# A change to a kernel

A Trainium2 kernel in raw Bass. Each change is traced through the code before it is run; then its result is given, and at the end why.

## The inputs

From the reference program:

~~~python
kernel_name = 'mk_flamingo_gated_d1_seqx_r4_29f8eb'
~~~

The reference program's inputs, by name, type and shape:

~~~text
x: float32 [4, 512, 256]
ctx_1024: float32 [4, 512, 256]
g_xattn: float32 [1]
g_ffn: float32 [1]
L0_xattn_Wq: float32 [256, 256]
L0_xattn_bq: float32 [256]
L0_xattn_Wk: float32 [256, 256]
L0_xattn_bk: float32 [256]
L0_xattn_Wv: float32 [256, 256]
L0_xattn_bv: float32 [256]
L0_xattn_Wo: float32 [256, 256]
L0_xattn_bo: float32 [256]
L0_ffn_router_w: float32 [8, 256]
L0_ffn_router_b: float32 [8]
L0_ffn_expert_w: float32 [8, 256, 256]
L0_ffn_expert_b: float32 [8, 256]
~~~

## The kernel

This version passes the check below. Parts that the changes do not touch are left out, as marked.

~~~python
from contextlib import ExitStack
import numpy as np
import concourse.bass as bass
from concourse import mybir
P = 128
B, L, D = 4, 512, 256
H, DK = 16, 16
E = 8
S = L // P
C = D // P
G = 4
J = 64
HC = P // DK
ROWS = B * H
PAIR = 2 * H
TILES = 2 * S
BLOCKS = TILES + E - 1
PAIRS = (BLOCKS + 1) // 2
RING = 3
TOPK = 6
EPS = 1e-5
F32 = mybir.dt.float32
# ... lines 23 to 25 left out
ALU = mybir.AluOpType
ACT = mybir.ActivationFunctionType
AX_X = mybir.AxisListType.X
SMALL = dict(hones=HC, crow=P, idn=P, order=E, parts=2, rb=E, gates=2, bias=D, rw=C * E, eb=D)
TABLES = dict(before=P, ones=P, step=E, lower=E * E, number=BLOCKS)
PER_ROUND = dict(
    stats_ok=S, aggr_ok=S, var_ok=1, ln_ok=1, rs_ok=1, newton_ok=4, xn_ok=S, half_ok=1, xc_ok=3,
    chalf_ok=1, cc_ok=3, xspec_done=C, cspec_done=C, xhi_ok=C, xlo_ok=C, chi_ok=C, clo_ok=C,
    q_done=C, k_done=C, k_ok=C, m_ok=3 * C, prod0_ok=2, prod_ok=1, sum_done=1, v_done=C, v_ok=C,
    wspec_done=C, n_ok=3 * C, vp0_ok=2, vp_ok=1, y_done=2, y_ok=2, even_done=1, odd_done=1, res1_ok=2, res2_ok=2,
    stats2_ok=S, aggr2_ok=S, var2_ok=1, ln2_ok=1, rs2_ok=1, newton2_ok=4, xn2_ok=S,
    turned_done=C, t_ok=C, logit_done=1, ebias_done=S, bias_ok=S,
# ... lines 38 to 41 left out
    cspec_ok=1, corr_done=1, corr_ok=1, top_ok=1, topi_ok=1, lasti_ok=1, wmax_ok=1, exp_ok=1, keep1_ok=1, keep2_ok=1,
    keep3_ok=1, wsum_ok=1, wr_ok=1, w_ok=1, wt_done=1, wt_ok=1, whalf_ok=1, wc_ok=3, wf_done=1, wfhi_ok=1, wflo_ok=1)
ONCE = """table_in small_in wqk_in wvo_in inv_in cnt_in pick_in ew_in gate_ok cleared tables_in scattered0 scattered1 out_done tables_ok whi_ok wlo_ok pick_ok
    ewhi_ok ewlo_ok ebhi_ok eblo_ok ebpart_ok eb_ok zero_ok""".split()
def after(name, r, k=None):
    n = PER_ROUND[name]
    return r * n + (n if k is None else k)
# ... lines 49 to 52 left out
    def angle(times, freqs):
        return 2 * np.pi * ((times[:, None] * freqs[None, :]) % L) / L
# ... lines 55 to 77 left out
def build(nc, x, ctx, wqk, wvo, ew, fwd_table, inv_table, small_in, counts, head_pick, sort_tables, out):
    es = ExitStack()
    with es:
        def sb(name, shape, dt=F32):
            return es.enter_context(nc.sbuf_tensor(name, shape, dt))
        bank = [es.enter_context(nc.psum_tensor(f"bank{n}", [P, 512], F32)) for n in range(8)]
        x_spec_ps = bank[0:2]
        c_spec_ps = [bank[2:4], bank[6:8], bank[0:2], bank[0:2]]
        q_ps = bank[2:4]
        k_ps = v_ps = bank[4:6]
        corr_spec_ps = bank[6]
        corr_ps = bank[7]
        wt_ps = bank[7]
        wf_ps = bank[7]
        wspec_ps = bank[0:2]
        y_ps = [bank[2:4], bank[4:6]] * 2
        even_ps = [bank[2], bank[4]] * 2
        odd_ps = [bank[3], bank[5]] * 2
        turned_ps = bank[6]
        logit_ps = bank[7][:, 0:TILES * E]
        rank_ps = bank[7][:, P:P + (TILES + 1) * E]
        mt_ps = bank[0][:, 0:2 * P]
        ebias_ps = bank[0:2]
        block_ps = [bank[n] for n in (2, 3, 6)]
        expert_ps = [bank[n] for n in (4, 5, 7)]
        fwd = sb("fwd", [P, 6 * P])
        inv = sb("inv", [P, G, L])
# ... lines 105 to 195 left out
        gathered = [[es.enter_context(nc.semaphore(f"gathered{r}_{t}")) for t in range(TILES)] for r in range(2)]
        sorted_x = [nc.dram_tensor(f"sorted_x{r}", (BLOCKS * P, D), F32, kind="Internal").ap() for r in range(2)]
        sorted_y = [nc.dram_tensor(f"sorted_y{r}", (BLOCKS * P, D), F32, kind="Internal").ap() for r in range(2)]
        s = {n: es.enter_context(nc.semaphore(n)) for n in (*PER_ROUND, *ONCE)}
        x_in = [es.enter_context(nc.semaphore(f"x_in{b}")) for b in range(B)]
        c_in = [es.enter_context(nc.semaphore(f"c_in{b}")) for b in range(B)]
        block = es.enter_context(nc.Block())
        def wait(eng, name, r, k=None):
            if after(name, r, k) > 0:
                eng.wait_ge(s[name], after(name, r, k))
        def f32(t):
            return t.bitcast(F32)
        @block.sync
        def _(sp):
            def load_x(b):
                sp.dma_start(x_sb[:, b], x[b].rearrange("(s p) d -> p s d", p=P)).then_inc(x_in[b], 16)
            def load_context(b):
                wait(sp, "cc_ok", b - 2)
                sp.dma_start(ctx_sb[:, b % 2], ctx[b].rearrange("(s p) d -> p s d", p=P)).then_inc(c_in[b], 16)
# ... lines 215 to 253 left out
            def context(b):
                p = b % 2
                pool.wait_ge(c_in[b], 16)
                wait(pool, "cspec_done", b - 2)
                pool.tensor_tensor(cc[:, p, 2:4], ctx_sb[:, p, 0:2], ctx_sb[:, p, 2:4], ALU.subtract).then_inc(s["cc_ok"], 1)
                pool.tensor_tensor(chalf[:, :, :], ctx_sb[:, p, 0:2], ctx_sb[:, p, 2:4], ALU.add).then_inc(s["chalf_ok"], 1)
                wait(pool, "chalf_ok", b)
                pool.tensor_tensor(cc[:, p, 0], chalf[:, 0], chalf[:, 1], ALU.add).then_inc(s["cc_ok"], 1)
                pool.tensor_tensor(cc[:, p, 1], chalf[:, 0], chalf[:, 1], ALU.subtract).then_inc(s["cc_ok"], 1)
                wait(pool, "cc_ok", b)
            def weights_low(n):
                pool.wait_ge(s["whi_ok"], n + 1)
                pool.tensor_tensor(w_lo[:, n], w_raw[:, n], f32(w_hi[:, n]), ALU.subtract).then_inc(s["wlo_ok"], 1)
            def spectra(m):
                return m.rearrange("p c g r j -> p (c g) r j")
            def real(b, a, done, op):
                a, o = spectra(a[:, :, :, :, :]), spectra(prod[:, b % 2])
                pool.tensor_tensor(o[:, :, 0], a[:, :, 0], a[:, :, 1], op).then_inc(s[done], 1)
            def ends(b, done):
                pool.tensor_copy(prod[:, b % 2, :, 0, :, 0], m1[:, :, 0, :, 0]).then_inc(s[done], 1)
            def correlate(b):
                wait(pool, "sum_done", b - 2)
                wait(pool, "m_ok", b)
                real(b, m1, "prod0_ok", ALU.add)
                m, o = spectra(m2[:, :, :, :, :]), spectra(prod[:, b % 2])
                pool.tensor_tensor(o[:, :, 1], m[:, :, 1], m[:, :, 0], ALU.subtract).then_inc(s["prod0_ok"], 1)
                wait(pool, "prod0_ok", b)
                ends(b, "prod_ok")
            def convolve(b):
                wait(pool, "sum_done", B - 1) if b < 2 else wait(pool, "y_done", b - 2)
                wait(pool, "n_ok", b)
                real(b, m1, "vp0_ok", ALU.subtract)
                wait(pool, "vp0_ok", b)
                ends(b, "vp_ok")
            def scatter(r):
                pool.wait_ge(s["cleared"], 32)
                wait(pool, "index_ok", r)
                for t in range(TILES):
                    wait(pool, "xn2_ok", 2 * r + t // S)
                    pool.indirect_dma_start(sorted_x[r], bass.IndirectOffsetOnAxis(index[:, r, t:t + 1], 0),
                                            xn2[2 * r + t // S][:, t % S], None).then_inc(s[f"scattered{r}"], 16)
            def gather(r):
                for k in range(4):
                    wait(pool, f"stored{k}", r)
                for t in range(TILES):
                    pool.indirect_dma_start(yg[r][t], None, sorted_y[r],
                                            bass.IndirectOffsetOnAxis(index[:, r, t:t + 1], 0)).then_inc(gathered[r][t], 16)
# ... lines 301 to 322 left out
            def log_root(b, var_ok, ln_ok, rs_ok):
                wait(act, var_ok, b)
                act.activation(root[:, b % 2, 1], root[:, b % 2, 0], ACT.Ln).then_inc(s[ln_ok], 1)
                wait(act, ln_ok, b)
                act.activation(root[:, b % 2, 2], root[:, b % 2, 1], ACT.Exp, scale=-0.5).then_inc(s[rs_ok], 1)
            def normalise(p, dst, src, done, tiles=range(S)):
                for t in tiles:
                    act.activation(dst(t), src(t), ACT.Identity, bias=root[:, p, 4, t:t + 1], scale=root[:, p, 3, t:t + 1]).then_inc(s[done], 1)
            def normalise_x(b):
                wait(act, "newton_ok", b)
                wait(act, "xc_ok", b - 1)
                normalise(b % 2, lambda t: xn[:, t], lambda t: x_sb[:, b, t], "xn_ok", range(2 if b < 2 else S))
            def normalise_tokens(b):
                wait(act, "newton2_ok", b)
                normalise(b % 2, lambda t: xn2[b][:, t], lambda t: x_sb[:, b, t], "xn2_ok")
            def split_weight(n):
                act.copy(w_hi[:, n], w_raw[:, n]).then_inc(s["whi_ok"], 1)
            def split_experts(ks):
                for k in ks:
                    act.copy(ew_hi[:, k], ew_raw[:, k]).then_inc(s["ewhi_ok"], 1)
            def x_spectrum(b):
                wait(act, "q_done", b - 2)
                for c in range(C):
                    wait(act, "xspec_done", b, c + 1)
                    act.copy(x_hi[:, b % 2, c], x_spec_ps[c][:, :]).then_inc(s["xhi_ok"], 1)
            def c_spectrum(b):
                for c in range(C):
                    wait(act, "cspec_done", b, c + 1)
                    act.copy(c_hi[:, b, c], c_spec_ps[b][c][:, :]).then_inc(s["chi_ok"], 1)
            def k_out(b):
                wait(act, "m_ok", b - 1)
                for c in range(C):
                    wait(act, "k_done", b, c + 1)
                    act.copy(k_sb[:, c], k_ps[c][:, :]).then_inc(s["k_ok"], 1)
            def v_out(b):
                for c in range(C):
                    wait(act, "v_done", b, c + 1)
                    act.copy(v_sb[:, b, c], v_ps[c][:, :]).then_inc(s["v_ok"], 1)
            def exponentials(r):
                wait(act, "top_ok", r)
                act.mul(last[:, 1:2], top[:, 0:1], -1.0 / DK).then_inc(s["wmax_ok"], 1)
                wait(act, "wmax_ok", r)
                act.activation(ex, corr, ACT.Exp, bias=last[:, 1:2], scale=1.0 / DK).then_inc(s["exp_ok"], 1)
            def weights_out(r):
                wait(act, "wf_done", r)
                wait(act, "wspec_done", 2 * r - 1)
                act.copy(wf_hi[:, :], wf_ps[0:PAIR, :]).then_inc(s["wfhi_ok"], 1)
            def y_out(b):
                wait(act, "odd_done", b - 2)
                wait(act, "cc_ok", B - 1)
                for h in range(2):
                    wait(act, "y_done", b, h + 1)
                    act.copy(y_sb[:, b % 2, 2 * h:2 * h + 2], y_ps[b][h][:, :].rearrange("p (g d) -> p g d", g=2)).then_inc(s["y_ok"], 1)
            def tokens_out(b):
                wait(act, "m_ok", B - 1)
                wait(act, "w_ok", 1)
                wait(act, "logit_done", b - 2)
                for c in range(C):
                    wait(act, "turned_done", b, c + 1)
                    act.copy(t_sb[b % 2][:, c], turned_ps[:, :]).then_inc(s["t_ok"], 1)
            def tables_out():
                act.wait_ge(s["tables_in"], 16)
                act.copy(counters, tables[:, 0:2 * P].rearrange("p (k m) -> p k m", k=2)).then_inc(s["tables_ok"], 1)
            def router(b):
                wait(act, "shift_ok", b)
                act.activation(lg[:, 2], lg[:, 1], ACT.Exp).then_inc(s["prob_ok"], 1)
            def masks_out(r):
                wait(act, "mt_done", r)
                wait(act, "ebias_done", 2 * r - 1)
                act.copy(mt[:, :, :], mt_ps.rearrange("p (b t) -> p b t", b=2)).then_inc(s["mt_ok"], 1)
            def blocks_out(r, k):
                wait(act, "block_turned", r, k + 1)
                wait(act, "block_done", r, k - 3) if k >= 4 else wait(act, "block_done", r - 1, PAIRS - 3 + k)
                n = min(2, BLOCKS - 2 * k) * D
                act.copy(b_hi[:, k % 4, 0:n], block_ps[k % RING][:, 0:n]).then_inc(s["bhi_ok"], 1)
            def products_out(r, k):
                wait(act, "block_done", r, k + 1)
                wait(act, f"stored{k % 4}", r, 16) if k >= 4 else wait(act, f"stored{k}", r - 1)
                n = min(2, BLOCKS - 2 * k)
                act.copy(ys[:, k % 4, 0:n * D], expert_ps[k % RING][:, 0:n * D]).then_inc(s["y_out_ok"], 1)
                wait(act, "y_out_ok", r, k + 1)
                act.dma_start(sorted_y[r][2 * k * P:(2 * k + n) * P].rearrange("(n p) d -> p n d", p=P),
                              ys[:, k % 4, 0:n * D].rearrange("p (n d) -> p n d", n=n)).then_inc(s[f"stored{k % 4}"], 16)
# ... lines 406 to 479 left out
        def _(dve):
            def variances(src, b, stats_ok, aggr_ok, var_ok):
                for t in range(S):
                    dve.bn_stats(stats[:, t], src(t)).then_inc(s[stats_ok], 1)
                wait(dve, stats_ok, b)
                for t in range(S):
                    dve.bn_aggr(mv[:, b % 2, t], stats[:, t]).then_inc(s[aggr_ok], 1)
                wait(dve, aggr_ok, b)
                dve.tensor_scalar(root[:, b % 2, 0], mv[:, b % 2, :, 1], EPS, None, ALU.add).then_inc(s[var_ok], 1)
            def roots(b, rs_ok, newton_ok):
                wait(dve, rs_ok, b)
                steps = root[:, b % 2]
                dve.scalar_tensor_tensor(steps[:, 1], steps[:, 2], -0.5, steps[:, 2], ALU.mult, ALU.mult).then_inc(s[newton_ok], 1)
                wait(dve, newton_ok, b, 1)
                dve.tensor_tensor(steps[:, 1], steps[:, 1], steps[:, 0], ALU.mult).then_inc(s[newton_ok], 1)
                wait(dve, newton_ok, b, 2)
                dve.scalar_tensor_tensor(steps[:, 3], steps[:, 1], 1.5, steps[:, 2], ALU.add, ALU.mult).then_inc(s[newton_ok], 1)
                wait(dve, newton_ok, b, 3)
                dve.scalar_tensor_tensor(steps[:, 4], mv[:, b % 2, :, 0], -1.0, steps[:, 3], ALU.mult, ALU.mult).then_inc(s[newton_ok], 1)
            def x_statistics(b):
                dve.wait_ge(x_in[b], 16)
                wait(dve, "xn_ok", b - 2)
                variances(lambda t: x_sb[:, b, t], b, "stats_ok", "aggr_ok", "var_ok")
            def x_roots(b):
                roots(b, "rs_ok", "newton_ok")
                if b < 2:
                    wait(dve, "newton_ok", b)
                    for t in range(2, S):
                        dve.tensor_scalar(xn[:, t], x_sb[:, b, t], mv[:, b, t, 0:1], root[:, b, 3, t:t + 1],
                                          ALU.subtract, ALU.mult).then_inc(s["xn_ok"], 1)
            def x_combinations(b):
                p = b % 2
                wait(dve, "xspec_done", b - 2)
                wait(dve, "xn_ok", b)
                dve.tensor_tensor(half[:, :, :], xn[:, 0:2], xn[:, 2:4], ALU.add).then_inc(s["half_ok"], 1)
                dve.tensor_tensor(xc[:, p, 2:4], xn[:, 0:2], xn[:, 2:4], ALU.subtract).then_inc(s["xc_ok"], 1)
                wait(dve, "half_ok", b)
                dve.tensor_tensor(xc[:, p, 0], half[:, 0], half[:, 1], ALU.add).then_inc(s["xc_ok"], 1)
                dve.tensor_tensor(xc[:, p, 1], half[:, 0], half[:, 1], ALU.subtract).then_inc(s["xc_ok"], 1)
                wait(dve, "xc_ok", b)
            def x_low(b):
                for c in range(C):
                    wait(dve, "xhi_ok", b, c + 1)
                    dve.tensor_tensor(x_lo[:, b % 2, c], x_spec_ps[c][:, :], f32(x_hi[:, b % 2, c]), ALU.subtract).then_inc(s["xlo_ok"], 1)
            def c_low(b):
                for c in range(C):
                    wait(dve, "chi_ok", b, c + 1)
                    dve.tensor_tensor(c_lo[:, b, c], c_spec_ps[b][c][:, :], f32(c_hi[:, b, c]), ALU.subtract).then_inc(s["clo_ok"], 1)
            def products(c, a_ps, k, done):
                a = a_ps[:, :].rearrange("p (g r j) -> p g r j", g=G, r=2)
                k = k.rearrange("p (g r j) -> p g r j", g=G, r=2)
                dve.tensor_tensor(m1[:, c], a, k, ALU.mult).then_inc(s[done], 1)
                dve.tensor_tensor(m2[:, c, :, 0], a[:, :, 0], k[:, :, 1], ALU.mult).then_inc(s[done], 1)
                dve.tensor_tensor(m2[:, c, :, 1], a[:, :, 1], k[:, :, 0], ALU.mult).then_inc(s[done], 1)
            def correlate(b):
                wait(dve, "prod_ok", b - 1)
                for c in range(C):
                    wait(dve, "k_ok", b, c + 1)
                    wait(dve, "q_done", b, c + 1)
                    products(c, q_ps[c], k_sb[:, c], "m_ok")
# ... lines 540 to 553 left out
            def split_experts(ks):
                for k in ks:
                    dve.wait_ge(s["ewhi_ok"], k + 1)
                    dve.tensor_tensor(ew_lo[:, k], ew_raw[:, k], f32(ew_hi[:, k]), ALU.subtract).then_inc(s["ewlo_ok"], 1)
            def correlation_spectra(r):
                wait(dve, "sum_done", 2 * r + 1)
                wait(dve, "w_ok", r - 1)
                dve.tensor_copy(corr_spec, corr_spec_ps[:, 0:G * ROWS].rearrange("p (g r) -> p g r", g=G)
                                [:, :, r * PAIR:(r + 1) * PAIR]).then_inc(s["cspec_ok"], 1)
            def rank(r):
# ... lines 564 to 587 left out
            def weight_combinations(r):
                wait(dve, "wt_done", r)
                dve.tensor_copy(wt, wt_ps[:, 0:S * PAIR].rearrange("p (s r) -> p s r", s=S)).then_inc(s["wt_ok"], 1)
                wait(dve, "wt_ok", r)
                dve.tensor_tensor(whalf, wt[:, 0:2], wt[:, 2:4], ALU.add).then_inc(s["whalf_ok"], 1)
                dve.tensor_tensor(wc[:, 2:4], wt[:, 0:2], wt[:, 2:4], ALU.subtract).then_inc(s["wc_ok"], 1)
                wait(dve, "whalf_ok", r)
                dve.tensor_tensor(wc[:, 0], whalf[:, 0], whalf[:, 1], ALU.add).then_inc(s["wc_ok"], 1)
                dve.tensor_tensor(wc[:, 1], whalf[:, 0], whalf[:, 1], ALU.subtract).then_inc(s["wc_ok"], 1)
                wait(dve, "wc_ok", r)
            def weights_low(r):
                wait(dve, "wfhi_ok", r)
                wait(dve, "wspec_done", 2 * r - 1)
                dve.tensor_tensor(wf_lo[:, :], wf_ps[0:PAIR, :], f32(wf_hi[:, :]), ALU.subtract).then_inc(s["wflo_ok"], 1)
            def split_biases():
                dve.wait_ge(s["ebhi_ok"], 1)
                dve.tensor_tensor(eb_lo, eb_raw, f32(eb_sb[:, :]), ALU.subtract).then_inc(s["eblo_ok"], 1)
                dve.wait_ge(s["eblo_ok"], 1)
                dve.tensor_scalar(eb_lo, eb_lo, parts[:, 1:2], None, ALU.mult).then_inc(s["ebpart_ok"], 1)
                dve.wait_ge(s["ebpart_ok"], 1)
                dve.scalar_tensor_tensor(eb_sb[:, :], f32(eb_sb[:, :]), parts[:, 0:1], eb_lo, ALU.mult, ALU.add).then_inc(s["eb_ok"], 1)
            def residual(b):
                wait(dve, "even_done", b)
                dve.wait_ge(s["gate_ok"], 2)
                for n in range(2):
                    dve.scalar_tensor_tensor(x_sb[:, b, 2 * n:2 * n + 2], even_ps[b][:, :].rearrange("p (s d) -> p s d", s=2), tg[:, 0:1],
                                             x_sb[:, b, 2 * n:2 * n + 2], ALU.mult, ALU.add).then_inc(s["res1_ok"], 1)
                wait(dve, "res1_ok", b)
                wait(dve, "odd_done", b)
                for n, k in ((0, 0), (1, 2)):
                    dve.scalar_tensor_tensor(x_sb[:, b, 2 * n:2 * n + 2], odd_ps[b][:, :].rearrange("p (s d) -> p s d", s=2), tg[:, k:k + 1],
                                             x_sb[:, b, 2 * n:2 * n + 2], ALU.mult, ALU.add).then_inc(s["res2_ok"], 1)
            def token_variances(b):
                wait(dve, "res2_ok", b)
                wait(dve, "xn_ok", B - 1)
                wait(dve, "xn2_ok", b - 2)
                variances(lambda t: x_sb[:, b, t], b, "stats2_ok", "aggr2_ok", "var2_ok")
            def router(r):
                def wide(t):
                    return t.unsqueeze(2).to_broadcast([P, TILES, E])
# ... lines 628 to 635 left out
                dve.scalar_tensor_tensor(lg[:, 3], lg[:, 1], 0.0, order.unsqueeze(1).to_broadcast([P, TILES, E]),
                                         ALU.is_equal, ALU.mult).then_inc(s["first_ok"], 1)
                wait(dve, "first_ok", r)
                dve.tensor_reduce(col[:, 3], lg[:, 3], AX_X, ALU.max).then_inc(s["big_ok"], 1)
                wait(dve, "big_ok", r)
                dve.wait_ge(s["tables_ok"], 1)
                wait(dve, "rank_done", r - 1)
                dve.tensor_tensor(chosen.rearrange("p (t e) -> p t e", e=E), lg[:, 3], wide(col[:, 3]), ALU.is_equal).then_inc(s["mask_ok"], 1)
                dve.wait_ge(s["zero_ok"], 2)
                for k in range(2):
                    dve.tensor_tensor(mask.rearrange("p b s e -> p (b s) e")[:, r * TILES:(r + 1) * TILES, k * E:(k + 1) * E],
                                      lg[:, 3], wide(col[:, 3]), ALU.is_equal).then_inc(s["mask_ok"], 1)
            def probabilities(r):
                wait(dve, "prob_ok", r)
                dve.tensor_reduce(col[:, 1], lg[:, 2], AX_X, ALU.add).then_inc(s["psum_ok"], 1)
                wait(dve, "psum_ok", r)
                dve.reciprocal(col[:, 2], col[:, 1]).then_inc(s["rden_ok"], 1)
                wait(dve, "rden_ok", r)
                dve.tensor_scalar(cw[:, 2 * r:2 * r + 2].rearrange("p b s -> p (b s)"), col[:, 2], tg[:, 1:2], None, ALU.mult).then_inc(s["cw_ok"], 1)
            def slots(r):
                def square(t, axis):
                    return t.unsqueeze(axis).to_broadcast([P, E, E])
                n = rank_sb[:, TILES * E:]
                cells = grid[:, 0:E * E].rearrange("p (a e) -> p a e", a=E)
                owners = grid.rearrange("p (n e) -> p n e", n=BLOCKS)
                taken = mask.rearrange("p b s e -> p (b s) e")[:, r * TILES:(r + 1) * TILES, 0:E]
                wait(dve, "mask_ok", r)
                wait(dve, "rank_done", r)
                dve.tensor_copy(rank_sb, rank_ps).then_inc(s["slot_ok"], 1)
                wait(dve, "slot_ok", r, 1)
                dve.tensor_tensor(cells, square(n, 2), square(table["step"], 1), ALU.is_gt).then_inc(s["slot_ok"], 1)
                wait(dve, "slot_ok", r, 2)
                dve.tensor_reduce(nblocks[:, 0], cells, AX_X, ALU.add).then_inc(s["slot_ok"], 1)
                wait(dve, "slot_ok", r, 3)
                dve.tensor_tensor(cells, square(nblocks[:, 0], 1), table["lower"].rearrange("p (a e) -> p a e", a=E), ALU.mult).then_inc(s["slot_ok"], 1)
                wait(dve, "slot_ok", r, 4)
                dve.tensor_reduce(nblocks[:, 1], cells, AX_X, ALU.add).then_inc(s["slot_ok"], 1)
                wait(dve, "slot_ok", r, 5)
                dve.scalar_tensor_tensor(cells, square(nblocks[:, 1], 1), float(P), rank_sb[:, 0:TILES * E].rearrange("p (t e) -> p t e", t=TILES),
                                         ALU.mult, ALU.add).then_inc(s["slot_ok"], 1)
                dve.tensor_tensor(nblocks[:, 2], nblocks[:, 1], nblocks[:, 0], ALU.add).then_inc(s["slot_ok"], 1)
                wait(dve, "slot_ok", r, 7)
                dve.tensor_tensor(cells, cells, taken, ALU.mult).then_inc(s["slot_ok"], 1)
                wait(dve, "slot_ok", r, 8)
                dve.tensor_reduce(slot[:, :], cells, AX_X, ALU.add).then_inc(s["slot_ok"], 1)
                wait(dve, "slot_ok", r, 9)
                dve.tensor_copy(index[:, r], slot[:, :]).then_inc(s["index_ok"], 1)
                dve.tensor_tensor(owners, nblocks[:, 2].unsqueeze(1).to_broadcast([P, BLOCKS, E]),
                                  table["number"].unsqueeze(2).to_broadcast([P, BLOCKS, E]), ALU.is_le).then_inc(s["slot_ok"], 1)
                wait(dve, "slot_ok", r, 10)
                dve.tensor_reduce(whose[:, :], owners, AX_X, ALU.add).then_inc(s["owner_ok"], 1)
                wait(dve, "owner_ok", r)
                dve.tensor_scalar(whose_int[:, r, 0:BLOCKS], whose[:, :], float(E - 1), None, ALU.min).then_inc(s["expert_ok"], 1)
            def biases(b):
                wait(dve, "cw_ok", b // 2)
                for t in range(S):
                    wait(dve, "ebias_done", b, t // 2 * 2 + 2)
                    dve.scalar_tensor_tensor(x_sb[:, b, t], ebias_ps[t // 2][:, t % 2 * D:t % 2 * D + D], cw[:, b, t:t + 1],
                                             x_sb[:, b, t], ALU.mult, ALU.add).then_inc(s["bias_ok"], 1)
            def blocks_low(r, k):
                wait(dve, "bhi_ok", r, k + 1)
                n = min(2, BLOCKS - 2 * k) * D
                dve.tensor_tensor(b_lo[:, k % 4, 0:n], block_ps[k % RING][:, 0:n], f32(b_hi[:, k % 4, 0:n]), ALU.subtract).then_inc(s["blo_ok"], 1)
            def add_products(r):
                for t in range(TILES):
                    b = 2 * r + t // S
                    wait(dve, "bias_ok", b, t % S + 1)
                    dve.wait_ge(gathered[r][t], 16)
                    dve.scalar_tensor_tensor(x_sb[:, b, t % S], yg[r][t], cw[:, b, t % S:t % S + 1], x_sb[:, b, t % S],
                                             ALU.mult, ALU.add).then_inc(s["sum_ok"], 1)
            x_statistics(0)
            x_roots(0)
            x_combinations(0)
            x_statistics(1)
            x_roots(1)
            x_statistics(2)
            x_combinations(1)
            x_low(0)
            x_roots(2)
            c_low(0)
            x_low(1)
            x_combinations(2)
            c_low(1)
            x_statistics(3)
            correlate(0)
            x_roots(3)
            split_experts(range(0, 2))
            x_low(2)
            x_combinations(3)
            c_low(2)
            split_experts(range(2, 4))
            correlate(1)
            split_experts(range(4, C * E // 2))
            x_low(3)
            c_low(3)
            correlation_spectra(0)
            rank(0)
            correlate(2)
            weight_combinations(0)
            split_biases()
            correlate(3)
            weights_low(0)
            convolve(0)
            correlation_spectra(1)
            convolve(1)
            rank(1)
            weight_combinations(1)
            residual(0)
            weights_low(1)
            token_variances(0)
            roots(0, "rs2_ok", "newton2_ok")
            convolve(2)
            residual(1)
            token_variances(1)
            convolve(3)
            roots(1, "rs2_ok", "newton2_ok")
            residual(2)
            token_variances(2)
            roots(2, "rs2_ok", "newton2_ok")
            router(0)
            residual(3)
            token_variances(3)
            slots(0)
            roots(3, "rs2_ok", "newton2_ok")
            probabilities(0)
            biases(0)
            router(1)
            biases(1)
            slots(1)
            probabilities(1)
            for k in range(PAIRS):
                blocks_low(0, k)
                if k == 3:
                    biases(2)
                if k == 6:
                    biases(3)
            for k in range(PAIRS):
                blocks_low(1, k)
            add_products(0)
            add_products(1)
        @block.tensor
        def _(pe):
            matmul = nc.tensor.matmul
            def keep_clock(ps, n):
                for _ in range(n):
                    matmul(ps[:, 0:P], zero[:, :], zero[:, :], start=True, stop=True)
            def transform(ps, rows, part, done):
                matmul(ps[0:rows, 2 * P:], part(2), fwd[:, 2 * P:4 * P], start=True, stop=False)
                matmul(ps[0:rows, 2 * P:], part(3), fwd[:, 4 * P:6 * P], start=False, stop=True)
                matmul(ps[0:rows, 0:P], part(0), fwd[:, 0:P], start=True, stop=True)
                matmul(ps[0:rows, P:2 * P], part(1), fwd[:, P:2 * P], start=True, stop=True).then_inc(s[done], 1)
            def project(ps, n, m, hi, lo, hi_ok, lo_ok, b, done):
                cols = slice(m * P, (m + 1) * P)
                for c in range(C):
                    wait(pe, hi_ok, b, c + 1)
                    matmul(ps[:, :], w_hi[:, n, c, cols], hi[:, c], start=(c == 0), stop=False)
                for c in range(C):
                    matmul(ps[:, :], w_lo[:, n, c, cols], hi[:, c], start=False, stop=False)
                for c in range(C):
                    wait(pe, lo_ok, b, c + 1)
                    matmul(ps[:, :], w_hi[:, n, c, cols], lo[:, c], start=False, stop=False)
                row = slice(32 * n, 32 * n + 1)
                matmul(ps[:, 0:2], bias[row, cols], crow[row, 0:2], start=False, stop=True).then_inc(s[done], 1)
            def x_spectrum(b):
                wait(pe, "xc_ok", b)
                for c in range(C):
                    wait(pe, "xlo_ok", b - 1, c + 1) if b < 3 else wait(pe, "clo_ok", b - 1, c + 1)
                    transform(x_spec_ps[c], P, lambda k: xc[:, b % 2, k, c * P:(c + 1) * P], "xspec_done")
            def c_spectrum(b):
                wait(pe, "cc_ok", b)
                for c in range(C):
                    if b >= 2:
                        wait(pe, "xlo_ok", b, c + 1)
                    transform(c_spec_ps[b][c], P, lambda k: cc[:, b % 2, k, c * P:(c + 1) * P], "cspec_done")
            def k_spectrum(b):
                for m in range(C):
                    if b >= 1:
                        wait(pe, "k_ok", b - 1, m + 1)
                    if b >= 2:
                        wait(pe, "v_ok", b - 2, m + 1)
                    project(k_ps[m], 1, m, c_hi[:, b], c_lo[:, b], "chi_ok", "clo_ok", b, "k_done")
            def q_spectrum(b):
                for m in range(C):
                    wait(pe, "clo_ok", 0, m + 1) if b == 0 else wait(pe, "m_ok", b - 1, 3 * m + 3)
                    project(q_ps[m], 0, m, x_hi[:, b % 2], x_lo[:, b % 2], "xhi_ok", "xlo_ok", b, "q_done")
            def v_spectrum(b):
                for m in range(C):
                    wait(pe, "k_ok", (1, 2, 3, 3)[b], m + 1)
                    wait(pe, "v_ok", b - 1, m + 1)
                    project(v_ps[m], 2, m, c_hi[:, b], c_lo[:, b], "chi_ok", "clo_ok", b, "v_done")
            def head_sums(b):
                wait(pe, "prod_ok", b)
                wait(pe, "clo_ok", 1)
                if b == 2:
                    wait(pe, "cspec_ok", 0)
                for c in range(C):
                    for g in range(G):
                        col = g * ROWS + b * H + c * HC
                        mm = matmul(corr_spec_ps[:, col:col + HC], prod[:, b % 2, c, g].rearrange("p r j -> p (r j)"), hones,
                                    start=True, stop=True)
                mm.then_inc(s["sum_done"], 1)
            def correlations(r):
                pe.wait_ge(s["inv_in"], 16)
                wait(pe, "cspec_ok", r)
                wait(pe, "wflo_ok", r - 1)
                for g in range(G):
                    mm = matmul(corr_ps[0:PAIR, :], corr_spec[:, g], inv[:, g], start=(g == 0), stop=(g == G - 1))
                mm.then_inc(s["corr_done"], 1)
            def turn_weights(r):
                wait(pe, "w_ok", r)
                for q in range(S):
                    mm = nc.tensor.transpose(wt_ps[:, q * PAIR:(q + 1) * PAIR], w_sb[:, q * P:(q + 1) * P], idn[0:PAIR, 0:PAIR])
                mm.then_inc(s["wt_done"], 1)
            def weight_spectrum(r):
                wait(pe, "wc_ok", r)
                transform(wf_ps, PAIR, lambda k: wc[:, k], "wf_done")
            def spread_weights(b):
                pe.wait_ge(s["pick_ok"], 1)
                wait(pe, "wflo_ok", b // 2)
                for c in range(C):
                    wait(pe, "n_ok", b - 1, 3 * c + 3)
                    matmul(wspec_ps[c][:, :], pick[:, b % 2, c], wf_hi[:, :], start=True, stop=False)
                    matmul(wspec_ps[c][:, :], pick[:, b % 2, c], wf_lo[:, :], start=False, stop=True).then_inc(s["wspec_done"], 1)
            def output_spectrum(b):
                wait(pe, "vp_ok", b)
                for h in range(2):
                    if b == 1:
                        wait(pe, "v_ok", B - 1, h + 1)
                    elif b >= 2:
                        wait(pe, ("res1_ok", "res2_ok")[h], b - 2)
                    for g in (2 * h, 2 * h + 1):
                        ps = y_ps[b][h][:, g % 2 * D:g % 2 * D + D]
                        for c in range(C):
                            mm = matmul(ps, prod[:, b % 2, c, g].rearrange("p r j -> p (r j)"), w_raw[:, 3, c],
                                        start=(c == 0), stop=(g > 0 and c == C - 1))
                        if g == 0:
                            mm = matmul(ps, crow[96:97, :], bias[96:97, :], start=False, stop=True)
                    mm.then_inc(s["y_done"], 1)
            def back_to_time(b):
                for h, (ps, done) in enumerate(((even_ps[b], "even_done"), (odd_ps[b], "odd_done"))):
                    wait(pe, "y_ok", b, h + 1)
                    for n in range(2):
                        for g in (2 * h, 2 * h + 1):
                            mm = matmul(ps[:, n * D:(n + 1) * D], inv[:, g, n * P:(n + 1) * P], y_sb[:, b % 2, g],
                                        start=(g == 2 * h), stop=(g == 2 * h + 1))
                    mm.then_inc(s[done], 1)
            def turn_tokens(b, c):
                wait(pe, "xn2_ok", b)
                wait(pe, "t_ok", b, c) if c else wait(pe, "t_ok", b - 1)
                for t in range(S):
                    mm = nc.tensor.transpose(turned_ps[:, t * P:(t + 1) * P], xn2[b][:, t, c * P:(c + 1) * P], idn)
                mm.then_inc(s["turned_done"], 1)
            def logits(b):
                wait(pe, "wflo_ok", 1)
                if b == 2:
                    wait(pe, "lg_ok", 0)
                    wait(pe, "slot_ok", 0, 1)
                wait(pe, "t_ok", b)
                for t in range(S):
                    col = (b % 2 * S + t) * E
                    for c in range(C):
                        mm = matmul(logit_ps[:, col:col + E], t_sb[b % 2][:, c, t * P:(t + 1) * P], rw_raw[:, c], start=(c == 0), stop=(c == C - 1))
                mm.then_inc(s["logit_done"], 1)
            def ranks(r):
                ps = rank_ps.rearrange("p (t e) -> p t e", e=E)
                marks = chosen.rearrange("p (t e) -> p t e", e=E)
                wait(pe, "mask_ok", r, 1)
                matmul(rank_ps, zero[:, :], tables[:, 0:(TILES + 1) * E], start=True, stop=False)
                matmul(ps[:, 0:TILES], counters[:, 0], marks, start=False, stop=False)
                for t in range(TILES):
                    mm = matmul(ps[:, t + 1:], counters[:, 1], marks[:, t].unsqueeze(1).to_broadcast([P, TILES - t, E]),
                                start=False, stop=(t == TILES - 1))
                mm.then_inc(s["rank_done"], 1)
            def turn_masks(r):
                wait(pe, "n_ok", B - 1)
                wait(pe, "bias_ok", 2 * r - 1)
                wait(pe, "mask_ok", r)
                for n in range(2):
                    mm = nc.tensor.transpose(mt_ps[:, n * P:(n + 1) * P], mask[:, 2 * r + n].rearrange("p s e -> p (s e)"), idn)
                mm.then_inc(s["mt_done"], 1)
            def expert_biases(b):
                wait(pe, "bias_ok", b - 1)
                wait(pe, "mt_ok", b // 2)
                pe.wait_ge(s["eb_ok"], 1)
                for t in range(S):
                    rows = slice(32 * t, 32 * t + 32)
                    if t % 2:
                        wait(pe, "ebias_done", b, t)
                    matmul(ebias_ps[t // 2][:, t % 2 * D:t % 2 * D + D], mt[rows, b % 2], eb_sb[rows, :], start=True, stop=True).then_inc(s["ebias_done"], 1)
            def experts_of_blocks(r):
                wait(pe, "expert_ok", r)
                _, whose = nc.values_load_multi_w_load_instructions(whose_int[0:1, r, 0:BLOCKS], engines=[pe.engine], min_val=0, max_val=E - 1,
                                                                    skip_runtime_bounds_check_because="a minimum bounds it")
                return whose
            def turn_blocks(r, k):
                if k >= RING:
                    wait(pe, "blo_ok", r, k - RING + 1)
                else:
                    wait(pe, "res2_ok", 2)
                    wait(pe, "t_ok", B - 1)
                    wait(pe, "blo_ok", r - 1)
                for n in range(2 * k, min(2 * k + 2, BLOCKS)):
                    wait(pe, f"xs_in{n // 4 % 2}", r, 16 * (n // 8 + 1))
                    for c in range(C):
                        mm = nc.tensor.transpose(block_ps[k % RING][:, (n % 2 * C + c) * P:(n % 2 * C + c + 1) * P],
                                                 xs[:, n % 8, c * P:(c + 1) * P], idn)
                mm.then_inc(s["block_turned"], 1)
            def experts(r, k, whose):
                wait(pe, "bhi_ok", r, k + 1)
                wait(pe, "blo_ok", r, k + 1)
                wait(pe, "y_out_ok", r, k - 2) if k >= RING else wait(pe, "y_out_ok", r - 1)
                if r == 0 and k < RING:
                    wait(pe, "res2_ok", 3)
                    wait(pe, "slot_ok", 1, 1)
                for n in range(2 * k, min(2 * k + 2, BLOCKS)):
                    def part(t, c):
                        return t[:, k % 4, (n % 2 * C + c) * P:(n % 2 * C + c + 1) * P]
                    def weight(w, c):
                        w = w[:, :, :].rearrange("p k (e d) -> p (k e) d", d=D)
                        return w[:, bass.ds(whose[n] + c * E, 1)].rearrange("p a d -> p (a d)")
                    terms = [(part(a, c), weight(w, c)) for c in range(C) for a, w in ((b_hi, ew_hi), (b_hi, ew_lo), (b_lo, ew_hi))]
                    for i, (a, w) in enumerate(terms):
                        mm = matmul(expert_ps[k % RING][:, n % 2 * D:n % 2 * D + D], a, w, start=(i == 0), stop=(i == len(terms) - 1))
                mm.then_inc(s["block_done"], 1)
            pe.wait_ge(s["zero_ok"], 1)
            keep_clock(bank[7], 24)
            pe.wait_ge(s["table_in"], 16)
            x_spectrum(0)
            c_spectrum(0)
            keep_clock(bank[7], 10)
            x_spectrum(1)
            pe.wait_ge(s["small_in"], 16)
            pe.wait_ge(s["wlo_ok"], 2)
            k_spectrum(0)
            c_spectrum(1)
            q_spectrum(0)
            x_spectrum(2)
            k_spectrum(1)
            c_spectrum(2)
            q_spectrum(1)
            x_spectrum(3)
            head_sums(0)
            pe.wait_ge(s["ewlo_ok"], C * E // 2)
            pe.wait_ge(s["wlo_ok"], 3)
            v_spectrum(0)
            c_spectrum(3)
            head_sums(1)
            k_spectrum(2)
            correlations(0)
            q_spectrum(2)
            v_spectrum(1)
            turn_weights(0)
            k_spectrum(3)
            q_spectrum(3)
            weight_spectrum(0)
            head_sums(2)
            spread_weights(0)
            v_spectrum(2)
            head_sums(3)
            spread_weights(1)
            correlations(1)
            v_spectrum(3)
            output_spectrum(0)
            turn_weights(1)
            back_to_time(0)
            weight_spectrum(1)
            output_spectrum(1)
            spread_weights(2)
            back_to_time(1)
            turn_tokens(0, 0)
            turn_tokens(0, 1)
            spread_weights(3)
            output_spectrum(2)
            logits(0)
            back_to_time(2)
            output_spectrum(3)
            turn_tokens(1, 0)
            back_to_time(3)
            turn_tokens(1, 1)
            logits(1)
            turn_tokens(2, 0)
            ranks(0)
            turn_tokens(2, 1)
            turn_masks(0)
            expert_biases(0)
            logits(2)
            turn_tokens(3, 0)
            turn_tokens(3, 1)
            logits(3)
            expert_biases(1)
            whose = [experts_of_blocks(0)]
            ranks(1)
            turn_masks(1)
            for r in range(2):
                turn_blocks(r, 0)
                turn_blocks(r, 1)
                for k in range(PAIRS):
                    if k + 2 < PAIRS:
                        turn_blocks(r, k + 2)
                    experts(r, k, whose[r])
                    if r == 0 and k == 1:
                        expert_biases(2)
                    if r == 0 and k == 4:
                        expert_biases(3)
                if r == 0:
                    whose.append(experts_of_blocks(1))
_INS = ("x", "ctx", "wqk", "wvo", "ew", "fwd_table", "inv_table", "small_in", "counts", "head_pick", "sort_tables")
def kernel(x, ctx_1024, g_xattn, g_ffn, L0_xattn_Wq, L0_xattn_bq, L0_xattn_Wk, L0_xattn_bk, L0_xattn_Wv, L0_xattn_bv,
           L0_xattn_Wo, L0_xattn_bo, L0_ffn_router_w, L0_ffn_router_b, L0_ffn_expert_w, L0_ffn_expert_b):
    import concourse.bacc as _bacc
    from concourse.bass_utils import run_bass_kernel_spmd as _run
    def turned(w):
        w = np.asarray(w)
        return w.T.reshape(C, P, w.shape[0]).transpose(1, 0, 2)
    fwd_table, inv_table = dft_tables()
    experts = np.asarray(L0_ffn_expert_w).transpose(2, 0, 1).reshape(C, P, E, D).transpose(1, 0, 2, 3).reshape(P, C * E // 2, 2 * D)
    wqk, wvo = (np.stack([turned(a), turned(b)], 1) for a, b in ((L0_xattn_Wq, L0_xattn_Wk), (L0_xattn_Wv, L0_xattn_Wo)))
    rows = np.arange(P)
    everywhere = lambda a: np.broadcast_to(np.asarray(a).reshape(1, -1), (P, np.asarray(a).size))
    attention_biases = np.repeat(np.stack([np.asarray(a) for a in (L0_xattn_bq, L0_xattn_bk, L0_xattn_bv, L0_xattn_bo)]), P // 4, 0)
    small = dict(
        hones=rows[:, None] // DK == np.arange(HC)[None],
        crow=everywhere(L * (rows == 0)),
        idn=np.eye(P),
        order=everywhere(np.arange(E, 0, -1)),
        parts=np.stack([rows % 32 // E == 0, rows % 32 // E == 1], 1),
        rb=everywhere(L0_ffn_router_b),
        gates=np.concatenate([everywhere(g_xattn), everywhere(g_ffn)], 1),
        bias=attention_biases,
        rw=turned(L0_ffn_router_w).reshape(P, C * E),
        eb=np.tile(np.asarray(L0_ffn_expert_b), (P // E, 1)))
    small = np.concatenate([small[n].astype(np.float32) for n in SMALL], 1)
    counts = np.broadcast_to(np.arange(L, dtype=np.float32), (PAIR, L))
    heads = np.arange(PAIR)[:, None, None, None] == np.arange(2)[:, None, None] * H + np.arange(C)[:, None] * HC + rows // DK
    head_pick = heads.reshape(PAIR, 2 * C * P).astype(np.float32)
    sort_tables = dict(
        before=rows[:, None] < rows,
        ones=np.ones((P, P)),
        step=everywhere(P * np.arange(E)),
        lower=everywhere(np.arange(E)[None] < np.arange(E)[:, None]),
        number=everywhere(np.arange(BLOCKS)))
    sort_tables = np.concatenate([sort_tables[n].astype(np.float32) for n in TABLES], 1)
    arrays = dict(zip(_INS, (x, ctx_1024, wqk, wvo, experts, fwd_table, inv_table, small, counts, head_pick, sort_tables)))
    arrays = {n: np.ascontiguousarray(a) for n, a in arrays.items()}
    nc = _bacc.Bacc("TRN2", target_bir_lowering=False, num_devices=1)
    aps = {n: nc.dram_tensor(n + "_dram", a.shape, mybir.dt.from_np(a.dtype), kind="ExternalInput").ap() for n, a in arrays.items()}
    out = nc.dram_tensor("out_dram", (B, L, D), F32, kind="ExternalOutput").ap()
    build(nc, **aps, out=out)
    r = _run(nc, [{n + "_dram": a for n, a in arrays.items()}], core_ids=[0])
    return r.results[0]["out_dram"]
~~~

## The check

Each version is built for the chip and then run in the instruction-level simulator with its race detector on. The run must end, and the outputs must be finite and agree with the reference within bounds. A version can fail by a data race, a semaphore race, a deadlock, NaN or inf, wrong values, a read of memory that it has not written, or a refusal by the build. The simulator fills memory that was never written with NaN and refuses most reads of bytes that still belong to an earlier tile. The race detector takes semaphore waits and drains, with what follows from them, as order. Queue order serves between TensorE's matmuls and transposes, except in the row-tile case below; on another engine it does not order a compute instruction's write after an earlier compute instruction's read, whatever the distance. It also counts as data races, when nothing orders them, two engines on one PSUM bank and 32-partition quadrant, reads included; two matmuls from different row tiles of one tiling mode into one bank and quadrant; and two Pool instructions in which different Q7 cores both read or both write the same 16 partitions, the cores being counted from each operand's start partition. A wait on an engine's compute instruction covers its earlier compute instructions. Most reads of SBUF or PSUM bytes last written under another tensor's name are refused, padding included.

## Change 1, to the kernel above

~~~diff
--- before.py
+++ after.py
@@ -833,6 +833,7 @@
                         col = g * ROWS + b * H + c * HC
                         mm = matmul(corr_spec_ps[:, col:col + HC], prod[:, b % 2, c, g].rearrange("p r j -> p (r j)"), hones,
                                     start=True, stop=True)
+                    keep_clock(corr_spec_ps[:, G * ROWS:], 1)
                 mm.then_inc(s["sum_done"], 1)
             def correlations(r):
                 pe.wait_ge(s["inv_in"], 16)
~~~

### Trace

1. The diff has one hunk, in `head_sums(b)`. Inside `for c in range(C)`, after the `for g` loop, it adds `keep_clock(corr_spec_ps[:, G * ROWS:], 1)`. It touches PSUM bank 6 (`corr_spec_ps = bank[6]`), the operand `zero`, and the position of the `sum_done` increment relative to the queue's last matmul.

2. Shapes. ROWS = B * H = 64 and G * ROWS = 256, so the view is columns 256 to 511. `keep_clock` takes `ps[:, 0:P]` of it, which is columns 256 to 383 of bank 6, 512 bytes per partition and inside the 2 KiB bank. The stationary operand is `zero[:, :]`. `ranks` uses the same operand to write all partitions of `rank_ps`, and the opening `keep_clock(bank[7], 24)` uses it on both sides. Is `zero` written by then? `pe.wait_ge(s["zero_ok"], 1)` comes before every PE matmul, and the passing code already reads `zero` after it. Operand legality closes.

3. Does the added matmul harm the sums? The head sums write `col = g * ROWS + b * H + c * HC`, width HC = 8. For b=0, c=0, g=0 that is columns 0 to 7. For b=3, c=1, g=3 it is 192 + 48 + 8 = 248 to 255. Nothing reaches 256. The new `start=True` clears the written bits of the whole bank, not the data, as the Trainium skill's PSUM page states. Each head sum is a single `start=True, stop=True` matmul, so no group is open across it. The values stay intact.

4. Where does the increment sit now? Trip c=0 issues four sums (g=0..3), then one zero matmul. Trip c=1 issues four sums, the last of them bound to `mm`, then a second zero matmul. `keep_clock` returns nothing and has its own scope, so `mm` remains the sum at c=1, g=3. `mm.then_inc(s["sum_done"], 1)` is therefore attached to the ninth of ten matmuls. The tenth, into bank 6, is issued after the instruction that signals.

5. Earlier accesses of bank 6. `c_spec_ps[1]` is `bank[6:8]`. Its readers are ACT's `c_spectrum(1)` and DVE's `c_low(1)`. `head_sums` has `wait(pe, "clo_ok", 1)`, value 4, and each `clo_ok` increment follows its `chi_ok` wait, so both readers are finished. The first call, `head_sums(0)`, is clear on this side.

6. Who reads bank 6 after `sum_done`? DVE's `correlation_spectra(0)` has `wait(dve, "sum_done", 2 * r + 1)`. With r=0 that is value 2, met by the ninth matmul of `head_sums(1)`. `wait(dve, "w_ok", r - 1)` is value 0 and emits nothing. It then copies from `corr_spec_ps[:, 0:G * ROWS]` on all 128 partitions. A wait covers PE instructions up to the incrementing one, so the zero matmul of c=0 is covered, and so are both of `head_sums(0)`. The tenth matmul of `head_sums(1)` is not.

7. Could another DVE wait cover that tenth matmul? Its PE successors are `k_spectrum(2)` and then `correlations(0)`. The DVE calls ahead of `correlation_spectra(0)` are `x_low(3)` and `c_low(3)`, which rest on `x_spectrum(3)` and `c_spectrum(3)`. PE issues both before `head_sums(1)`. `correlate(1)` needs `q_done` and `k_ok` of batch 1, earlier still. `split_experts` depends only on ACT copies. None signals from beyond the tenth matmul.

8. Could PE be held until the read is over? `wait(pe, "cspec_ok", 0)` is in `head_sums(2)` and in `correlations(0)`, both later than the tenth matmul. Nothing stands between the ninth and the tenth. The matmul write and the DVE read are unordered in both directions.

9. Do the disjoint columns help? The write covers 256 to 383 and the read lies within 0 to 255. The PSUM page of the Trainium skill says that a TensorE write and a VectorE read in one bank and quadrant collide at disjoint columns too. All four quadrants are shared here.

10. Remaining places. `correlation_spectra(1)` waits for `sum_done` 4 and meets the same pattern with the tail of `head_sums(3)`; `convolve` is partly left out, so whether it supplies a cover there is not judged. For `head_sums(2)`, `cspec_ok` 1 orders the earlier read before the writes. `turned_ps` in bank 6 is written later on the PE queue, and ACT reads it only after `turned_done`, which covers the zero matmuls. The `sum_done` counts are unchanged, so no deadlock or semaphore race arises.

11. Weighed: values, shapes and counts hold. The trailing matmul of `head_sums(1)` shares bank 6 with the DVE copy of `correlation_spectra(0)`, and no ordering exists on any schedule. The forecast is a data race of the PSUM bank kind, met first at that pair.

Verdict before the run: it fails with a data race (chance of passing: 4 in 100).

### Result

The version failed with a data race.

~~~text
PsumBankConflict: PSUM bank conflict (core 0): DVE READ(bank6) and the earlier PE WRITE(bank6) both use PSUM bank 6, partitions 0-31, and nothing orders them: the earlier instruction is PE instruction #188 and engine DVE is only synchronized with PE instructions through #187.
Prior Instruction I-1640 :  PE Matmult out=[dt.float32@bank6_set+256:[[512, 128], [1, 128]]] in=[dt.float32@zero_set:[[128, 128], [1, 128]], dt.float32@zero_set:[[128, 128], [1, 128]]] start_tensor_calc=True stop_tensor_calc=True tile_size=(128, 128) tile_position=(0, 0) 
Current Instruction I-887 : DVE TensorCopy wait:S[sum_done]>=2 out=[dt.float32@xn_set:[[1024, 128], [1, 128]]] in=[dt.float32@bank6_set:[[512, 128], [64, 4], [1, 32]]]  update:S[cspec_ok]++1
~~~

## Trying a fix

Steps 4 and 6 to 9 found it: PE instruction #188, I-1640, is the trailing zero matmul of `head_sums(1)` at offset 256 of bank 6; `sum_done` sits on #187, so the DVE TensorCopy I-887, waiting for 2, is synchronized only through #187.

~~~diff
--- before.py
+++ after.py
@@ -830,9 +830,9 @@
                     wait(pe, "cspec_ok", 0)
                 for c in range(C):
+                    keep_clock(corr_spec_ps[:, G * ROWS:], 1)
                     for g in range(G):
                         col = g * ROWS + b * H + c * HC
                         mm = matmul(corr_spec_ps[:, col:col + HC], prod[:, b % 2, c, g].rearrange("p r j -> p (r j)"), hones,
                                     start=True, stop=True)
-                    keep_clock(corr_spec_ps[:, G * ROWS:], 1)
                 mm.then_inc(s["sum_done"], 1)
             def correlations(r):
~~~

Both zero matmuls of every call now precede the sum that carries `sum_done`, so waits for 2 and 4 cover them, `head_sums(3)` included. They still follow the waits for `prod_ok`, `clo_ok` and, at b=2, `cspec_ok`. Counts, columns and the number of added matmuls stay. The bank clear comes between complete single-matmul groups and touches no data. A second hidden fault is the small remaining risk. Chance of passing: 95 in 100.

The patched version passed the check.

The run confirms that moving both `keep_clock` calls ahead of the `g` loops cures the fault and keeps the two added matmuls per call; the patched version was not run on a chip. It gives up only their place: none now follows the last sums. The same edit closes the tail of `head_sums(3)`, whose hazard no message reached, so that this pair would have failed is not shown.

## Why change 1 failed

The deciding rule is that two engines on one bank and quadrant need an order even at disjoint columns. The check applies it, and the Trainium skill's PSUM page states it as measured on trn2. In the passing kernel the increment sat on the last matmul into the bank before the copy, and `wait(pe, "cspec_ok", 0)` held `head_sums(2)` back.

A chip has the same hazard: by that page an overlap raises `PSUM_COLLISION` and can spoil the read. Whether the two overlap on a given chip run was not tried.

The trace in hindsight. Steps 4, 6 and 8 decided it and hold: the signal on the ninth of ten matmuls, the copy released at `sum_done` 2, and no wait that holds PE back. The result bears out step 7, which found no other covering wait. Step 10 left the tail of `head_sums(3)` against `correlation_spectra(1)` unjudged because `convolve` is partly left out; the message does not reach that pair, and the patched version has no trailing matmul there. That pair was not run on its own.

To carry over. When a matmul is added to a TensorE sequence, check whether it lands after the instruction that carries the completion increment, and whether the reader that increment releases uses the same PSUM bank and quadrant, whatever the columns, with no other wait that orders the two.
